# A change to a kernel

A Trainium2 kernel in raw Bass. Each change is traced through the code before it is run; then its result is given, and at the end why.

## The inputs

From the reference program:

~~~python
kernel_name = 'mk_early_fusion_d1_tok_img4096_r4_9c5c8c'
~~~

The reference program's inputs, by name, type and shape:

~~~text
x: float32 [16, 128, 64, 2]
txt: float32 [16, 77, 1024]
L0_tok_log_dt: float32 [128]
L0_tok_B: float32 [128, 64, 2]
L0_tok_inv_A_real: float32 [128, 64]
L0_tok_A_imag: float32 [128, 64]
L0_attn_Wqkv: float32 [1024, 1088]
L0_attn_Wo: float32 [1024, 1024]
L0_ffn_base_W: float32 [1024, 1024]
L0_ffn_base_b: float32 [1024]
L0_ffn_router_W: float32 [15, 1024]
L0_ffn_router_b: float32 [15]
L0_ffn_A: float32 [8, 16, 1024]
L0_ffn_B: float32 [8, 1024, 16]
L0_ffn_expert_map: int32 [15]
~~~

## The kernel

This version passes the check below. Parts that the changes do not touch are left out, as marked.

~~~python
import math
from contextlib import ExitStack
import numpy as np
import concourse.bass as bass
from concourse import mybir
F32, F32R, I32 = mybir.dt.float32, mybir.dt.float32r, mybir.dt.int32
ALU, ACT, AX = mybir.AluOpType, mybir.ActivationFunctionType, mybir.AxisListType
SEQS, CH, STATES = 16, 128, 64
TXT, DM = 77, 1024
S = CH + TXT
TOK = SEQS * S
HEADS, HD = 32, 32
KC = DM // 128
EXPERTS, RANK, ROUTES = 8, 16, 15
ER = EXPERTS * RANK
EPS = 1e-5
AH = DM // 128
ROUND = 1.5 * 2.0 ** 23
TWO_PI = 6.28318
HCH = 16
MIX_STEPS = CH // HCH
QRING = 3
PAIRS = SEQS // 2
PT = 2 * S
SLOTS = 9
BANKS = 3
GH = 8
UNITS = 8
TILES = [(0, 0, CH), (0, CH, TXT), (1, 0, CH), (1, CH, TXT)]
FULL = TOK // 128
REST = TOK - FULL * 128
ARW = 144
EARLY = 3
TILES_OUT = FULL + 1
LATER = TILES_OUT - EARLY
# ... lines 36 to 41 left out
def wait_apart(eng, sem, count, met, met_count=1):
# ... lines 43 to 48 left out
class Chain:
    def __init__(self, eng, sem, base=0, met=None):
        self.eng, self.sem, self.base, self.n, self.met = eng, sem, base, 0, met
    def issued(self, ins):
        self.n += 1
        ins.then_inc(self.sem, 1)
    def wait(self, apart=False):
        if apart:
            wait_apart(self.eng, self.sem, self.base + self.n, self.met)
        else:
            self.eng.wait_ge(self.sem, self.base + self.n)
    def done(self, ins, apart=False):
        self.n += 1
        ins.then_inc(self.sem, 1)
        if apart:
            wait_apart(self.eng, self.sem, self.base + self.n, self.met)
        else:
            self.eng.wait_ge(self.sem, self.base + self.n)
# ... lines 67 to 78 left out
def exp_exact(nc, link, y, x, n, r):
# ... lines 80 to 82 left out
    link(v.scalar_tensor_tensor(out=r, in0=n, scalar=-0.693359375, in1=x, op0=ALU.mult, op1=ALU.add))
    link(v.scalar_tensor_tensor(out=r, in0=n, scalar=0.693359375 - math.log(2.0), in1=r, op0=ALU.mult, op1=ALU.add))
    link(v.tensor_scalar(y, r, 1.0 / 5040, None, ALU.mult))
    for k in (6, 5, 4, 3, 2, 1):
        link(v.scalar_tensor_tensor(out=y, in0=y, scalar=1.0 / math.factorial(k), in1=r, op0=ALU.add, op1=ALU.mult))
    link(v.tensor_scalar(n.bitcast(I32), n, 2.0 ** 23, 127 * 2.0 ** 23, ALU.mult, ALU.add))
    link(v.scalar_tensor_tensor(out=y, in0=y, scalar=1.0, in1=n, op0=ALU.add, op1=ALU.mult))
def mixer_block(nc, ctx, io, W):
    def sb(name, shape, dt=F32):
        return ctx.enter_context(nc.sbuf_tensor(name, shape, dt))
    def sem(name):
        return ctx.enter_context(nc.semaphore(name))
# ... lines 95 to 110 stand in the diff
    re_ready, tanh_ready, base_turns = sem("re_ready"), sem("tanh_ready"), sem("base_turns")
    ph_ready, sin_ready, tab_ready = sem("ph_ready"), sem("sin_ready"), sem("tab_ready")
    frac_ready, wave_ready = sem("frac_ready"), sem("wave_ready")
    q_ready, x2_ready, x_ready = sem("q_ready"), sem("x2_ready"), sem("x_ready")
# ... lines 115 to 140 stand in the diff
                if k < KC:
                    sp.dma_start(stage[:, k % 2, :], io["Wqkv"][k * 128:(k + 1) * 128, 0:DM]).then_inc(w_loaded[k % 2], 64)
                else:
                    kv = stage[:, k % 2, :].rearrange("p (k m) -> p k m", m=128)
                    src = io["Wqkv"][:, DM:DM + 2 * HD].rearrange("(k p) m -> p k m", p=128)
                    for q in range(4):
                        sp.dma_start(kv[:, :, q * HD:(q + 1) * HD],
                                     src[:, :, (q // 3) * HD:(q // 3 + 1) * HD]).then_inc(w_loaded[k % 2], 16)
            load_piece(0)
            load_piece(1)
            sp.dma_start(io["h_dram"].rearrange("(c s) d -> c s d", s=S)[:, CH:S, :], io["txt"]).then_inc(txt_copied, 16)
            for step in range(MIX_STEPS):
                if step + 2 < PIECES:
                    load_piece(step + 2)
                if step == 1:
# ... lines 156 to 172 stand in the diff
            nc.scalar.activation(TH, RE, ACT.Tanh, scale=0.5).then_inc(tanh_ready, 1)
# ... lines 174 to 180 stand in the diff
            def wave(step):
                q = Q[:, step % QRING]
                act.wait_ge(frac_ready, step + 1)
                nc.scalar.activation(q, q, ACT.Sin, scale=-TWO_PI, bias=phase[:, 1:2]).then_inc(wave_ready, 1)
            def magnitudes(step):
                if step == 0:
                    act.wait_ge(ph_ready, 4)
                    nc.scalar.activation(tab[:, 3], tab[:, 3], ACT.Exp).then_inc(sin_ready, 1)
                else:
                    act.wait_ge(q_ready, step)
# ... lines 191 to 220 stand in the diff
            link, free = one.done, one.issued
            v = nc.vector
            dve.wait_ge(par_loaded, 16)
            exp_exact(nc, link, DT_ARE, LDT_IAR, PAIR0, PAIR1)
            link(v.tensor_scalar(ARE, ARE, -1.0, None, ALU.mult))
            v.tensor_tensor(RE, ARE, DT, ALU.mult).then_inc(re_ready, 1)
            link(v.tensor_tensor(TURNS, AIM, DT, ALU.mult))
            v.tensor_scalar(TURNS, TURNS, 1.0 / (2.0 * math.pi), None, ALU.mult).then_inc(base_turns, 1)
# ... lines 229 to 235 stand in the diff
                link(v.tensor_scalar(tab[:, i], tab[:, 0], phase[:, 2 * i:2 * i + 1], ROUND, ALU.add, ALU.add))
# ... lines 237 to 245 stand in the diff
                    dve.wait_ge(frac_ready, step)
                link(v.tensor_tensor(turn_b[:], TURNS[:, hs].unsqueeze(2).to_broadcast((128, HCH, 128)),
                                     bvals[:].unsqueeze(1).to_broadcast((128, HCH, 128)), ALU.mult))
                if step >= QRING:
# ... lines 250 to 257 stand in the diff
            link(v.tensor_tensor(T3, AIM, AIM, ALU.mult))
            link(v.tensor_tensor(T2, T2, T3, ALU.add))
            link(v.reciprocal(INV, T2))
            link(v.tensor_scalar(INV, INV, 2.0, None, ALU.mult))
            dve.wait_ge(tanh_ready, 1)
            link(v.tensor_scalar(T0, TH, -1.0, 1.0, ALU.mult, ALU.add))
            link(v.reciprocal(T0, T0))
# ... lines 265 to 278 left out
            link(v.tensor_tensor(T3, TH, INV, ALU.mult))
            free(v.tensor_tensor(T0, BRE, T2, ALU.mult))
            free(v.tensor_tensor(T1, BIM, T3, ALU.mult))
            free(v.tensor_tensor(TH, BRE, T3, ALU.mult))
            link(v.tensor_tensor(T4, BIM, T2, ALU.mult))
            free(v.tensor_tensor(DRE, T0, T1, ALU.subtract))
            link(v.tensor_tensor(DIM_, TH, T4, ALU.add))
# ... lines 286 to 292 stand in the diff
                free(v.tensor_tensor(ta, dre, t1, ALU.mult))
                free(v.tensor_tensor(tc, dim, t2, ALU.mult))
                free(v.tensor_tensor(td, dre, t2, ALU.mult))
                link(v.tensor_tensor(te, dim, t1, ALU.mult))
                free(v.tensor_tensor(G1[:, hs], ta, tc, ALU.subtract))
                v.scalar_tensor_tensor(out=G2[:, hs], in0=td, scalar=-1.0, in1=te, op0=ALU.mult, op1=ALU.subtract).then_inc(tab_ready, 1)
            dve.wait_ge(sin_ready, 5)
            tables(0, link, free)
            for step in range(MIX_STEPS):
                hs = slice(step * HCH, (step + 1) * HCH)
                if step + 1 < MIX_STEPS:
                    fraction(step + 1, link)
                if step >= 2:
                    dve.wait_ge(mix_done, (step - 1) * BANKS_STEP)
# ... lines 307 to 334 stand in the diff
                    if j % 4 == 3:
                        last.then_inc(mix_done, 1)
def attention_block(nc, ctx, io, W):
    def sb(name, shape, dt=F32):
        return ctx.enter_context(nc.sbuf_tensor(name, shape, dt))
    def pb(name, shape):
        return ctx.enter_context(nc.psum_tensor(name, shape, F32))
    def sem(name):
        return ctx.enter_context(nc.semaphore(name))
    ident = W["ident"]
# ... lines 345 to 347 left out
    stats, mv = sb("stats", [128, 4, 2, 6]), sb("mv", [128, 4, 2])
    rstd, rtmp, veps = sb("rstd", [128, 4]), sb("rtmp", [128, 4]), sb("veps", [128, 4])
# ... lines 350 to 358 left out
    P = sb("P", [128, 2, GH, CH + S])
    nmax, den, rden = (sb(n, [128, 2, 2, 2, 4]) for n in ("nmax", "den", "rden"))
    PTR = sb("PTR", [128, 2, GH, S + TXT])
# ... lines 362 to 367 left out
    const_loaded, const_ready = sem("att_const_loaded"), sem("att_const_ready")
    h_loaded = W["h_loaded"]
    chain = sem("att_dve_chain")
# ... lines 371 to 387 left out
    MAIN = [("q", 0), ("q", 1), ("q", 2), "kv", ("q", 3), ("q", 4), ("q", 5), ("q", 6), ("q", 7)]
    Q_SLOT = [MAIN.index(("q", k)) for k in range(KC)]
    KV_SLOT = MAIN.index("kv")
    MAIN_BANK = [0, 1, 0, 1, 0, 1, 0, 1, 2]
    VT_BANK = 2
    V_SLOT = 6
    LN_SLOT = SLOTS - 1
    LN_AT, LN_BANK, FIRST_BANK = [0, 1, 3, 4, 6, 8, 10, 12], [0, 1, 0, 1, 1, 1, 1, 1], [i % BANKS for i in range(KC)]
    def ln_chunk(slot, i, after):
        at = (slot - LN_SLOT) % SLOTS * GH + i - after
        return LN_AT.index(at) if at in LN_AT else None
# ... lines 399 to 416 left out
    def wo_piece(last, slot, i, after=0):
        turn = GH * slot + i - after + (GH * SLOTS if last is None else 0)
        return SPLIT_AT.index(turn) if last in (True, None) and turn in SPLIT_AT else None
    OUT_FROM, HALVES = 4, 2 * EARLY
# ... lines 421 to 423 left out
    def out_half(slot, i, after=0):
        at = GH * slot + i - OUT_FROM - after
# ... lines 426 to 452 left out
    with nc.Block() as block:
        @block.sync
        def _(sp):
            def load_h(p, s):
                c, t0, n = TILES[s]
                r0 = p * PT + (c * S + t0)
                sp.dma_start(ht[0:n, s, :], io["h_dram"][bass.ds(r0, n), :]).then_inc(h_loaded[s], 16)
            def stack_q(p, k):
                g, r = k // 2, k % 2
                wait_apart(sp, main_read, SLOTS * p + Q_SLOT[k] + 1, const_loaded, 32)
                wait_count(sp, scores_done, 64 * p + 16 * g - 16)
                for row, src in ((0, q_hi), (HD, q_hi), (2 * HD, q_lo)):
                    sp.dma_start(Qs[row:row + HD, g % 2, 4 * r:4 * r + 4, :].bitcast(F32),
                                 src[:, r, :].bitcast(F32)).then_inc(q_stacked[r], 16)
            def store_att(p, j):
                g, b = j // 2, j % 2
                sp.wait_ge(att_copied, 8 * p + j + 1)
                dst = io["att_dram"].rearrange("(k p) t -> p k t", p=128)[:, 2 * g:2 * g + 2, bass.ds(p * PT + b * S, S)]
                sp.dma_start(dst, att[:, b, :, :]).then_inc(att_stored[b], 16)
            def load_wo(n):
                if n >= WO_RING:
                    sp.wait_ge(wo_lo, 2 * (n - WO_RING + 1))
                if MAIN[n] == "kv":
# ... lines 476 to 482 stand in the diff
            def load_res(t):
                sp.dma_start(ht[:, RES_SLOT[t], :], io["h_dram"][t * 128:(t + 1) * 128, :]).then_inc(res_loaded[t], 16)
            def store_res(t):
                sp.wait_ge(half_read, 2 * t + 2)
                sp.dma_start(io["h_dram"][t * 128:(t + 1) * 128, :], ht[:, RES_SLOT[t], :]).then_inc(res_stored, 16)
# ... lines 488 to 537 left out
        def _(pe):
# ... lines 539 to 553 left out
            def turn(p, j, i):
# ... lines 555 to 557 left out
                bank, src = pt[i % 2], P[:, j % 2, i, :]
# ... lines 559 to 562 left out
            def values(p, j):
# ... lines 564 to 568 left out
                for q in range(4):
                    rows = slice(32 * q, 32 * q + 32)
                    nc.tensor.matmul(o[rows, 0:2 * S], V0[:, b, :], PT0[:, j % 2, q:q + 5:4, :], start=True, stop=False)
                for q in range(4):
                    rows = slice(32 * q, 32 * q + 32)
# ... lines 574 to 581 left out
            def turn_ln(p, i):
# ... lines 583 to 589 left out
                for s, (c, t0, n) in enumerate(TILES):
                    at = c * S + t0
# ... lines 592 to 621 left out
            def out_step(half, k):
# ... lines 623 to 632 left out
                cols = slice(512 * (half % 2), 512 * (half % 2) + 512)
# ... lines 634 to 660 left out
        def _(act):
            def exp_head(p, j, i):
                act.wait_ge(scores_biased, 64 * p + 8 * j + i + 1)
                for t, (rows, cols) in enumerate(((slice(0, CH), slice(0, CH)), (slice(0, TXT), slice(CH, CH + S)))):
                    at = (rows, j % 2, i // 4, t, slice(i % 4, i % 4 + 1))
# ... lines 666 to 676 left out
            def hi_part(p, slot):
                what, src = MAIN[slot], pr[MAIN_BANK[slot]]
# ... lines 679 to 719 left out
        def _(pool):
            def body(p, first, last):
                for slot, main, sj, tj, aj in slots(p, first, last):
                    for unit, half in ((tj, 1), (sj, 0)):
                        if unit is None:
                            continue
                        q, j = unit
                        pool.wait_ge(recip_done, 16 * q + 2 * j + half + 1)
                        for t, (n, cols) in enumerate(((CH, slice(0, CH)), (TXT, slice(CH, CH + S)))):
                            w = P[0:n, j % 2, 4 * half:4 * half + 4, cols]
                            r = rden[0:n, j % 2, half, t, :].unsqueeze(2).to_broadcast((n, 4, cols.stop - cols.start))
                            lastp = nc.gpsimd.tensor_tensor(w, w, r, ALU.mult)
                        lastp.then_inc(probs_ready, 1)
            nc.gpsimd.memset(Ks[:].bitcast(F32), 0.0).then_inc(rows_ready, 1)
            pool.wait_ge(rows_ready, 1)
            pool.wait_ge(const_loaded, 32)
            nc.gpsimd.tensor_copy(Ks[96:100], crow[96:100, 16:16 + 4 * (S + 1)].rearrange("p (v b t) -> p v b t", v=2, b=2)).then_inc(rows_ready, 1)
            nc.gpsimd.tensor_copy(Qs[96:100].rearrange("p s h t -> p (s h) t"),
                                  crow[96:100, 0:16].unsqueeze(2).to_broadcast((4, 16, PT))).then_inc(rows_ready, 1)
            visit(body)()
# ... lines 740 to 745 left out
        def _(dve):
# ... lines 747 to 761 left out
            def a_lo(t):
                dve.wait_ge(ta_hi, t + 1)
                v.tensor_tensor(aT[t % 2][1], W["at"][:, t % 2], aT[t % 2][0].bitcast(F32), ALU.subtract).then_inc(ta_lo, 1)
            def add_half(half):
                t, cols = half // 2, slice(512 * (half % 2), 512 * (half % 2) + 512)
                dve.wait_ge(half_done, half + 1)
                dve.wait_ge(res_loaded[t], 16)
                v.tensor_tensor(ht[:, RES_SLOT[t], cols], pr[half % BANKS][:, 0:512], ht[:, RES_SLOT[t], cols], ALU.add).then_inc(half_read, 1)
            def lo_ln(p, i):
                dve.wait_ge(ln_hi, KC * p + i + 1)
                v.tensor_tensor(xT[1][:, i, :], pr[banks_of(p)[i]][:, 0:PT], xT[0][:, i, :].bitcast(F32), ALU.subtract).then_inc(ln_read, 1)
            def lo_part(p, slot):
                what, src = MAIN[slot], pr[MAIN_BANK[slot]]
                dve.wait_ge(main_hi, SLOTS * p + slot + 1)
                if what == "kv":
                    rows = src[HD:2 * HD, 0:PT].rearrange("p (b t) -> p b t", b=2)
                    for var in range(2):
                        at = Ks[HD:2 * HD, var, :, 0:S]
                        lastv = v.tensor_tensor(at, rows, at.bitcast(F32), ALU.subtract)
                    lastv.then_inc(main_read, 1)
                else:
                    k = what[1]
                    v.scalar_tensor_tensor(out=q_lo[:, k % 2, :], in0=src[:, 0:PT], scalar=-SCALE,
                                           in1=q_hi[:, k % 2, :].bitcast(F32), op0=ALU.mult, op1=ALU.subtract).then_inc(main_read, 1)
            def copy_v(p):
                dve.wait_ge(vt_turned, p + 1)
                wait_count(dve, av_done, 8 * p)
                src = pr[VT_BANK][:, 0:128].rearrange("p (b t d) -> p b t d", b=2, t=2)
                v.tensor_copy(V0[:], src[:, :, 0, :])
                v.tensor_copy(V1[0:TXT], src[0:TXT, :, 1, :]).then_inc(vt_read, 1)
            def ln_stats(p, step, link):
                s, part = step // 3, step % 3
                n = TILES[s][2]
                if part == 0:
                    dve.wait_ge(h_loaded[s], 16 * (p + 1))
# ... lines 797 to 803 stand in the diff
                if step == 0:
                    link.issued(v.tensor_scalar(veps[:], mv[:, :, 1], EPS, None, ALU.add))
                else:
                    link.issued(rsqrt_step(nc, step - 1, rstd[:], veps[:], rtmp[:]))
            def ln_apply(p, s, link):
                n = TILES[s][2]
                if s == 0:
                    link.wait()
                v.tensor_scalar(ht[0:n, s, :], ht[0:n, s, :], mv[0:n, s, 0:1], rstd[0:n, s:s + 1],
                                ALU.subtract, ALU.mult).then_inc(xn_ready, 1)
            def body(p, first, last):
                link = Chain(dve, chain, CHAINS * (p + 1) if last is False else 0, const_ready)
                for slot, main, sj, tj, aj in slots(p, first, last):
                    for i in range(GH):
# ... lines 818 to 829 left out
                        if k is not None:
                            dve.wait_ge(wo_hi, k + 1)
                            hi, lo = (half_of(part_of(W[w], k // 2), k % 2) for w in ("wq_hi", "wq_lo"))
                            v.tensor_tensor(lo, half_of(wo_stage(k // 2), k % 2), hi.bitcast(F32), ALU.subtract).then_inc(wo_lo, 1)
# ... lines 834 to 850 left out
                                    ln_apply(p + 1, s, link)
                        turning = tj if i >= 4 else aj
                        if turning is not None:
                            copy_turned(*turning, (i + 4) % GH)
            v.memset(den[:], 1.0)
# ... lines 856 to 864 stand in the diff
            for step in range(RSQRT_LINKS + 1):
# ... lines 866 to 871 stand in the diff
def mlp_block(nc, ctx, io, W):
    def sb(name, shape, dt=F32):
        return ctx.enter_context(nc.sbuf_tensor(name, shape, dt))
    def pb(name):
        return ctx.enter_context(nc.psum_tensor(name, [128, 512], F32))
    def sem(name):
        return ctx.enter_context(nc.semaphore(name))
    ident = W["ident"]
    PIECES = KC + 2
    COLS = ARW + DM
    TURN_AT = 5
    CHUNKS = [(0, 390), (390, 780), (780, COLS)]
    w_hi, w_lo = sb("w2_hi", [128, KC, COLS], F32R), sb("w2_lo", [128, KC, COLS], F32R)
    def w2_part(w, k):
        if k < KC:
            return w[:, k, ARW:COLS]
        half = (k - KC) * KC // 2
# ... lines 889 to 892 left out
    def part(hi_lo, off, n, w):
        return [t[:, off:off + n * w].rearrange("p (k m) -> p k m", k=n) for t in hi_lo]
    early = (W["wq_hi"], W["wq_lo"])
    wo, wB = part(early, 0, KC, DM), part(early, KC * DM, 1, DM)
    w2 = (w_hi, w_lo)
    base_b, rout_b = W["ht"][:, 3, :], sb("rout_b", [128, ROUTES])
    emap, emapf, sel_map = sb("emap", [128, ROUTES], I32), sb("emapf", [128, ROUTES]), sb("sel_map", [128, EXPERTS, ROUTES])
    at, a_loaded = W["at"], W["a_loaded"]
    aT = [sb("aT_hi", [128, 2, KC, 128], F32R), sb("aT_lo", [128, 2, KC, 128], F32R)]
    h2, xn = W["ht"][:, 0:2, :], W["ht"][:, 2, :]
    xT = [sb("x2T_hi", [128, KC, 128], F32R), sb("x2T_lo", [128, KC, 128], F32R)]
    stats, mv, rstd, rtmp, veps = sb("stats2", [128, 2, 6]), sb("mv2", [128, 2]), sb("rstd2", [128, 1]), sb("rtmp2", [128, 1]), sb("veps2", [128, 1])
# ... lines 905 to 909 left out
    wo_ps, x_ps, base_ps = [pb("wo0"), pb("wo1")], [pb("x0"), pb("x1")], [pb(f"b{i}") for i in range(len(CHUNKS))]
    ar_ps, z_ps = base_ps[0], pb("zp")
    OUT_AT = [(max(lo, ARW) - lo, slice(max(lo, ARW) - ARW, hi - ARW)) for lo, hi in CHUNKS]
    const_loaded, w_loaded = sem("mlp_const_loaded"), [sem(f"w2_loaded{i}") for i in range(PIECES)]
    hi_split, lo_split = sem("w2_hi_done"), sem("w2_lo_done")
    r_loaded = [sem("r_loaded0"), sem("r_loaded1")]
    a_hi, a_lo, wo_done, wo_read = sem("a_hi"), sem("a_lo"), sem("wo_done"), sem("wo_read")
    x_ready, biased = sem("x2_ready"), sem("h2_biased")
# ... lines 918 to 920 left out
    base_done, first_read, out_ready, setup, chain = sem("base_done"), sem("b0_read"), sem("out_ready"), sem("mlp_setup"), sem("mlp_chain")
    out_stored = [sem("out_stored0"), sem("out_stored1")]
    def visit(eng, body):
        size = lambda u: 0 if u > FULL else (REST if u == LATER - 1 else 128)
        pairs = (LATER - 3) // 2
        for u in range(2):
            body(u, u % 2, u // 2, 128, 128, 128)
        with eng.Fori(1, pairs) as i:
            for par in range(2):
                body(i * 2 + par, par, i, 128, 128, 128)
        for u in range(2 * pairs, FULL + 1):
# ... lines 932 to 937 stand in the diff
        @block.sync
        def _(sp):
            def load_att(t, par, n):
# ... lines 941 to 947 stand in the diff
            for k in range(PIECES):
                sp.dma_start(raw(k), srcs[k]).then_inc(w_loaded[k], 16)
            load_res(1, 1, 128)
            sp.dma_start(base_b, io["base_b"].partition_broadcast(128)).then_inc(const_loaded, 16)
            sp.dma_start(rout_b[:], io["router_b"].partition_broadcast(128)).then_inc(const_loaded, 16)
            sp.dma_start(emap[:], io["expert_map"].partition_broadcast(128)).then_inc(const_loaded, 16)
# ... lines 954 to 962 stand in the diff
            sp.wait_ge(out_stored[0], 16 * ((FULL + 2) // 2))
            sp.wait_ge(out_stored[1], 16 * ((FULL + 1) // 2))
        @block.tensor
        def _(pe):
            def three(bank, n, lhs, w, cols, K, start=True, stop=True, between=None, between_at=KC // 2, reopen=False):
# ... lines 968 to 975 left out
            def turn_z(t, n):
                pe.wait_ge(z_ready, t + 1)
                nc.tensor.transpose(z_ps[:, 0:n], z[0:n, :], ident[0:n, 0:n]).then_inc(zT_done, 1)
            def attn_out(t, par, n, between=None):
                a = [w[:, par] for w in aT]
                pe.wait_ge(a_lo, t + 1)
# ... lines 982 to 985 left out
                three(wo_ps[1], n, a, wo, slice(512, 1024), KC).then_inc(wo_done, 1)
            def transpose_x(t, n, half):
                if half == 0:
                    pe.wait_ge(x_ready, t + 1)
# ... lines 990 to 993 left out
            def body(t, par, half_t, n, n1, n2):
# ... lines 995 to 1015 left out
                for i, (bank, (at_col, cols)) in enumerate(zip(base_ps, OUT_AT)):
                    three(bank[:, at_col:at_col + cols.stop - cols.start], n, zz, wB, cols, 1, start=False, reopen=(i == 0)).then_inc(base_done, 1)
# ... lines 1018 to 1023 left out
        def _(act):
            def x_hi(t, n):
                for half in range(2):
                    act.wait_ge(xT_done, 2 * t + half + 1)
                    src = x_ps[half][:, :].rearrange("p (q t) -> p q t", q=4)[:, :, 0:n]
                    nc.scalar.activation(xT[0][:, 4 * half:4 * half + 4, 0:n], src, ACT.Copy).then_inc(xT_hi, 1)
            def a_split(half_t, t, par, n):
                act.wait_ge(a_loaded[par], 16 * half_t + 16)
                wait_count(act, wo_done, t - 1)
                nc.scalar.activation(aT[0][:, par, :, 0:n], at[:, par, :, 0:n], ACT.Copy).then_inc(a_hi, 1)
            def body(t, par, half_t, n, n1, n2):
                act.wait_ge(logits_ready, t + 1)
                nc.scalar.activation(ex[0:n], lg[0:n], ACT.Exp, bias=nm[0:n, 0:1], accum_out=dn[0:n, 0:1]).then_inc(exp_ready, 1)
                act.wait_ge(zT_done, t + 1)
                nc.scalar.activation(zT[0][:, 0:n], z_ps[:, 0:n], ACT.Copy).then_inc(zT_hi, 1)
                if n2 and attends(t + 2):
                    a_split(half_t + 1, t + 2, par, n2)
                if n1:
                    x_hi(t + 1, n1)
            a_split(0, 0, 0, 128)
            a_split(0, 1, 1, 128)
            for k in range(PIECES):
                act.wait_ge(w_loaded[k], 16)
                nc.scalar.activation(w2_part(w_hi, k), raw(k), ACT.Copy).then_inc(hi_split, 1)
            x_hi(0, 128)
            visit(act, body)
        @block.gpsimd
# ... lines 1051 to 1057 stand in the diff
            pool.wait_ge(const_loaded, 48)
            add_bias(0, 0, 128)
            visit(pool, body)
        LINKS = (5 + RSQRT_LINKS) + 9
        @block.vector
        def _(dve):
            v = nc.vector
            def residual_ln(t, par, half_t, n, link):
                dve.wait_ge(r_loaded[par], 16 * half_t + 16)
                if attends(t):
                    dve.wait_ge(wo_done, t + 1)
# ... lines 1069 to 1081 stand in the diff
            def x_lo(t, n, half):
                dve.wait_ge(xT_hi, 2 * t + half + 1)
                src = x_ps[half][:, :].rearrange("p (q t) -> p q t", q=4)[:, :, 0:n]
                c = slice(4 * half, 4 * half + 4)
                v.tensor_tensor(xT[1][:, c, 0:n], src, xT[0][:, c, 0:n].bitcast(F32), ALU.subtract).then_inc(xT_lo, 1)
# ... lines 1087 to 1093 stand in the diff
                link.done(v.max(m8[0:n], lg[0:n]))
                v.tensor_scalar(nm[0:n], m8[0:n, 0:1], -1.0, None, ALU.mult).then_inc(logits_ready, 1)
                wait_apart(dve, exp_ready, t + 1, setup)
                link.done(v.max(e8[0:n], ex[0:n]), apart=True)
                link.done(v.match_replace(er[0:n], e8[0:n], ex[0:n], 0.0))
                link.done(v.tensor_tensor(er[0:n], ex[0:n], er[0:n], ALU.subtract))
                link.done(v.tensor_tensor(wsel[0:n], er[0:n].unsqueeze(1).to_broadcast((n, EXPERTS, ROUTES)), sel_map[0:n], ALU.mult))
# ... lines 1101 to 1107 left out
            def body(t, par, half_t, n, n1, n2):
# ... lines 1109 to 1115 left out
                v.tensor_tensor(zT[1][:, 0:n], z_ps[:, 0:n], zT[0][:, 0:n].bitcast(F32), ALU.subtract).then_inc(zT_lo, 1)
# ... lines 1117 to 1120 left out
                dve.wait_ge(biased, t + 1)
# ... lines 1122 to 1144 left out
def build(nc, io):
    with ExitStack() as whole:
        W = {"ident": whole.enter_context(nc.sbuf_tensor("ident", [128, 128], F32))}
        W["ht"] = whole.enter_context(nc.sbuf_tensor("ht", [128, 4, DM], F32))
        W["h_loaded"] = [whole.enter_context(nc.semaphore(f"h_loaded{i}")) for i in range(4)]
        for n in ("wq_hi", "wq_lo"):
            W[n] = whole.enter_context(nc.sbuf_tensor(n, [128, (KC + 1) * DM], F32R))
        with ExitStack() as ctx:
            mixer_block(nc, ctx, io, W)
        W["at"] = whole.enter_context(nc.sbuf_tensor("at", [128, 2, KC, 128], F32))
        W["a_loaded"] = [whole.enter_context(nc.semaphore(f"a_loaded{i}")) for i in range(2)]
# ... lines 1156 to 1159 left out
def constants():
# ... lines 1161 to 1165 left out
    rows = np.zeros((4, 16 + 4 * (S + 1)), f)
# ... lines 1167 to 1190 left out
def kernel(**inputs):
# ... lines 1192 to 1196 left out
    arw[:, 0:ER] = g["L0_ffn_A"].reshape(ER, DM).T
    arw[:, ER:ER + ROUTES] = g["L0_ffn_router_W"].T
    laid = {
        "x_re": x[..., 0].transpose(2, 1, 0),
        "x_im": x[..., 1].transpose(2, 1, 0),
        "txt": g["txt"],
# ... lines 1203 to 1209 stand in the diff
        "ARW": arw.reshape(KC, 128, 144).transpose(1, 0, 2),
        "BT": g["L0_ffn_B"].transpose(0, 2, 1).reshape(ER, DM),
        "expert_map": g["L0_ffn_expert_map"],
        **constants(),
    }
    nc = bacc.Bacc("TRN2", target_bir_lowering=False, num_devices=1)
    arrays, io = {}, {}
    for name, a in laid.items():
        a = np.ascontiguousarray(a)
        arrays[f"in_{name}"] = a
        io[name] = nc.dram_tensor(f"in_{name}", a.shape, mybir.dt.from_np(a.dtype), kind="ExternalInput").ap()
    io["h_dram"] = nc.dram_tensor("h_dram", (TOK, DM), F32, kind="Internal").ap()
    io["att_dram"] = nc.dram_tensor("att_dram", (DM, TOK), F32, kind="Internal").ap()
    io["base_dram"] = nc.dram_tensor("base_dram", (DM, DM), F32, kind="Internal").ap()
    io["arw_dram"] = nc.dram_tensor("arw_dram", (128, KC, ARW), F32, kind="Internal").ap()
    io["out"] = nc.dram_tensor("out_0", (TOK, DM), F32, kind="ExternalOutput").ap()
# ... lines 1226 to 1228 left out
~~~

## The check

Each version is built for the chip and then run in the instruction-level simulator with its race detector on. The run must end, and the outputs must be finite and agree with the reference within bounds. A version can fail by a data race, a semaphore race, a deadlock, NaN or inf, wrong values, a read of memory that it has not written, or a refusal by the build. The simulator fills memory that was never written with NaN and refuses most reads of bytes that still belong to an earlier tile.

## Change 1, to the kernel above

~~~diff
--- before.py
+++ after.py
@@ -95,16 +95,17 @@
     xre, xim = sb("xre", [128, CH, SEQS]), sb("xim", [128, CH, SEQS])
     par = sb("par", [128, 5, CH])
     bvals, avals, phase = sb("bvals", [128, 128]), sb("avals", [128, AH]), sb("phase", [128, 6])
-    small = sb("small", [128, 16, CH])
+    small = sb("small", [128, 6, CH])
     tab = sb("tab", [128, 4, CH, AH])
     turn_b, mag_b = (W["ht"][:, 2 * i:2 * i + 2, :].rearrange("p s d -> p (s d)").rearrange("p (h b) -> p h b", h=HCH) for i in range(2))
     Q = sb("Q", [128, QRING, HCH, 128])
     X, X2 = sb("X", [128, 2, HCH, AH, SEQS]), sb("X2", [128, 2, HCH, AH, SEQS])
-    Y = sb("Y", [128, HCH, 128])
+    Y = sb("Y", [128, 2, HCH, 128])
     stage = sb("w_stage", [128, 2, DM])
     BANKS_STEP = HCH // 4
     ps = [ctx.enter_context(nc.psum_tensor(f"mix_ps{i}", [128, 4, 128], F32)) for i in range(2 * BANKS_STEP)]
-    par_loaded, loaded, txt_copied = sem("par_loaded"), sem("mix_loaded"), sem("txt_copied")
+    par_loaded, steps_loaded, x_loaded = sem("par_loaded"), sem("steps_loaded"), sem("x_loaded")
+    ident_loaded, txt_copied = sem("ident_loaded"), sem("txt_copied")
     w_loaded = [sem("w_loaded0"), sem("w_loaded1")]
     w_hi, w_lo = sem("w_hi"), sem("w_lo")
     chain, mag_ready = sem("mix_dve_chain"), sem("mag_ready")
@@ -115,26 +116,29 @@
     mix_done, y_copied = sem("mix_done"), sem("y_copied")
     y_stored, w2_copied = sem("y_stored"), sem("w2_copied")
     LDT_IAR, BRE, BIM, AIM = par[:, 0:2], par[:, 2], par[:, 3], par[:, 4]
-    DT, ARE, RE, TURNS, TH, F_D, SIN1, SIN2, T0, T1, T2, T3, DRE, DIM_, INV, T4 = (small[:, i] for i in range(16))
-    DT_ARE, PAIR0, PAIR1 = small[:, 0:2], small[:, 8:10], small[:, 10:12]
+    DT, ARE, RE, TURNS, DRE, DIM_ = (small[:, i] for i in range(6))
+    early = X2[:, 1].rearrange("p h a c -> p (h a c)")[:, 0:10 * CH].rearrange("p (i h) -> p i h", h=CH)
+    TH, F_D, SIN1, SIN2, T0, T1, T2, T3, INV, T4 = (early[:, i] for i in range(10))
+    DT_ARE, PAIR0, PAIR1 = small[:, 0:2], early[:, 4:6], early[:, 6:8]
     G1, G2 = tab[:, 0], tab[:, 3]
     PIECES = KC + 1
     h_rows = io["h_dram"].rearrange("(c s) (a b) -> a c s b", s=S, b=128)
     def piece(dst, k):
         return dst[:, k * DM:(k + 1) * DM]
     STORED_STEP = 16 * AH
-    LOADS = 8
+    STEPS_LOADS, X_LOADS = 3, 4
+    LAST, QUARTERS = MIX_STEPS - 1, 4
     with nc.Block() as block:
         @block.sync
         def _(sp):
             halves = (slice(0, 64), slice(64, 128))
             sp.dma_start(par[:], io["par"]).then_inc(par_loaded, 16)
             for dst, name in ((bvals, "bvals"), (avals, "avals"), (phase, "phase")):
-                sp.dma_start(dst[:], io[name]).then_inc(loaded, 16)
+                sp.dma_start(dst[:], io[name]).then_inc(steps_loaded, 16)
             for dst, name in ((xre, "x_re"), (xim, "x_im")):
                 for half in halves:
-                    sp.dma_start(dst[half], io[name]).then_inc(loaded, 16)
-            sp.dma_start(W["ident"][:], io["ident"]).then_inc(loaded, 16)
+                    sp.dma_start(dst[half], io[name]).then_inc(x_loaded, 16)
+            sp.dma_start(W["ident"][:], io["ident"]).then_inc(ident_loaded, 16)
             def load_piece(k):
                 if k >= 2:
                     sp.wait_ge(w_lo, k - 1)
@@ -156,17 +160,18 @@
                     for dst, name in (("base_dram", "base_WT"), ("arw_dram", "ARW")):
                         sp.dma_start(io[dst], io[name]).then_inc(w2_copied, 16)
                 if step == MIX_STEPS - 1:
-                    sp.wait_ge(q_ready, MIX_STEPS)
+                    sp.wait_ge(q_ready, LAST + QUARTERS)
                     for c in range(2):
                         sp.dma_start(W["ht"][0:TXT, 2 * c + 1, :], io["txt"][c]).then_inc(W["h_loaded"][2 * c + 1], 16)
                 sp.wait_ge(y_copied, step + 1)
-                for a in range(AH):
-                    sp.dma_start(h_rows[a][:, step * HCH:(step + 1) * HCH, :], Y[a * SEQS:(a + 1) * SEQS]).then_inc(y_stored, 16)
+                for a in range(AH if step < LAST else AH // 2):
+                    sp.dma_start(h_rows[a][:, step * HCH:(step + 1) * HCH, :], Y[a * SEQS:(a + 1) * SEQS, step % 2]).then_inc(y_stored, 16)
             sp.wait_ge(y_stored, STORED_STEP * MIX_STEPS)
             for c in range(2):
                 sp.dma_start(W["ht"][0:CH, 2 * c, :], io["h_dram"][c * S:c * S + CH, :]).then_inc(W["h_loaded"][2 * c], 16)
             sp.wait_ge(txt_copied, 16)
             sp.wait_ge(w2_copied, 32)
+            sp.wait_ge(ident_loaded, 16)
         @block.scalar
         def _(act):
             act.wait_ge(re_ready, 1)
@@ -174,7 +179,7 @@
             act.wait_ge(ph_ready, 1)
             nc.scalar.activation(SIN1, F_D, ACT.Sin, scale=-TWO_PI / 2).then_inc(sin_ready, 1)
             nc.scalar.activation(SIN2, F_D, ACT.Sin, scale=-TWO_PI).then_inc(sin_ready, 1)
-            act.wait_ge(loaded, 16 * LOADS)
+            act.wait_ge(steps_loaded, 16 * STEPS_LOADS)
             for i in (1, 2):
                 act.wait_ge(ph_ready, 1 + i)
                 nc.scalar.activation(tab[:, i], tab[:, i], ACT.Sin, scale=-TWO_PI, bias=phase[:, 2 * i + 1:2 * i + 2]).then_inc(sin_ready, 1)
@@ -191,30 +196,35 @@
                 for j in range(HCH):
                     h = step * HCH + j
                     last = nc.scalar.activation(mag_b[:, j, :], bvals[:], ACT.Exp, scale=RE[:, h:h + 1])
-                last.then_inc(mag_ready, 1)
+                    if j == HCH - 1 or (step == LAST and j % 4 == 3):
+                        last.then_inc(mag_ready, 1)
+            def hi_piece(k):
+                act.wait_ge(w_loaded[k % 2], 64 * (k // 2 + 1))
+                nc.scalar.activation(piece(W["wq_hi"], k), stage[:, k % 2, :], ACT.Copy).then_inc(w_hi, 1)
             def copy_out(step):
-                if step == 0:
+                if step == 1:
                     act.wait_ge(tab_ready, 2)
-                else:
-                    act.wait_ge(y_stored, STORED_STEP * step)
+                elif step >= 2:
+                    act.wait_ge(y_stored, STORED_STEP * (step - 1))
                 for q in range(BANKS_STEP):
                     act.wait_ge(mix_done, step * BANKS_STEP + q + 1)
-                    last = nc.scalar.activation(Y[:, 4 * q:4 * q + 4, :], ps[step % 2 * BANKS_STEP + q][:], ACT.Copy)
+                    last = nc.scalar.activation(Y[:, step % 2, 4 * q:4 * q + 4, :], ps[step % 2 * BANKS_STEP + q][:], ACT.Copy)
                 last.then_inc(y_copied, 1)
             for step in range(MIX_STEPS):
-                for part in ((wave, magnitudes), (magnitudes, wave))[step % 2]:
+                if step == LAST:
+                    hi_piece(PIECES - 1)
+                for part in ((wave, magnitudes) if step % 2 == 0 or step == LAST else (magnitudes, wave)):
                     part(step)
+                if step == 0:
+                    hi_piece(0)
+                if step < LAST:
+                    hi_piece(step + 1)
                 if step >= 1:
                     copy_out(step - 1)
-            copy_out(MIX_STEPS - 1)
-        @block.gpsimd
-        def _(pool):
-            def lo_piece(k):
-                pool.wait_ge(w_hi, k + 1)
-                nc.gpsimd.tensor_tensor(piece(W["wq_lo"], k), stage[:, k % 2, :], piece(W["wq_hi"], k).bitcast(F32), ALU.subtract).then_inc(w_lo, 1)
-            for k in range(PIECES):
-                lo_piece(k)
-            pool.wait_ge(w_lo, PIECES)
+            copy_out(LAST)
+            act.wait_ge(y_copied, MIX_STEPS)
+            for a in range(AH // 2, AH):
+                act.dma_start(h_rows[a][:, LAST * HCH:CH, :], Y[a * SEQS:(a + 1) * SEQS, LAST % 2]).then_inc(y_stored, 16)
         @block.vector
         def _(dve):
             one = Chain(dve, chain)
@@ -229,7 +239,7 @@
             dve.wait_ge(base_turns, 1)
             link(v.tensor_scalar(F_D, TURNS, ROUND, None, ALU.add))
             v.scalar_tensor_tensor(out=F_D, in0=F_D, scalar=ROUND, in1=TURNS, op0=ALU.subtract, op1=ALU.subtract).then_inc(ph_ready, 1)
-            dve.wait_ge(loaded, 16 * LOADS)
+            dve.wait_ge(steps_loaded, 16 * STEPS_LOADS)
             tb, ab = TURNS.unsqueeze(2).to_broadcast((128, CH, AH)), avals[:].unsqueeze(1).to_broadcast((128, CH, AH))
             link(v.tensor_tensor(tab[:, 0], tb, ab, ALU.mult))
             for i in (1, 2):
@@ -237,9 +247,9 @@
                 v.scalar_tensor_tensor(out=tab[:, i], in0=tab[:, i], scalar=ROUND, in1=tab[:, 0], op0=ALU.subtract, op1=ALU.subtract).then_inc(ph_ready, 1)
             dve.wait_ge(re_ready, 1)
             v.tensor_tensor(tab[:, 3], RE.unsqueeze(2).to_broadcast((128, CH, AH)), ab, ALU.mult).then_inc(ph_ready, 1)
-            def hi_piece(k):
-                dve.wait_ge(w_loaded[k % 2], 64 * (k // 2 + 1))
-                v.tensor_copy(piece(W["wq_hi"], k), stage[:, k % 2, :]).then_inc(w_hi, 1)
+            def lo_piece(k):
+                dve.wait_ge(w_hi, k + 1)
+                v.tensor_tensor(piece(W["wq_lo"], k), stage[:, k % 2, :], piece(W["wq_hi"], k).bitcast(F32), ALU.subtract).then_inc(w_lo, 1)
             def fraction(step, link):
                 hs = slice(step * HCH, (step + 1) * HCH)
                 if step >= 1:
@@ -250,8 +260,6 @@
                     dve.wait_ge(mix_done, (step - QRING + 1) * BANKS_STEP)
                 q = Q[:, step % QRING]
                 link(v.tensor_scalar(q, turn_b[:], phase[:, 0:1], ROUND, ALU.add, ALU.add))
-                if step >= 1:
-                    hi_piece(step - 1)
                 v.scalar_tensor_tensor(out=q, in0=q, scalar=ROUND, in1=turn_b[:], op0=ALU.subtract, op1=ALU.subtract).then_inc(frac_ready, 1)
             fraction(0, link)
             free(v.tensor_tensor(T2, ARE, ARE, ALU.mult))
@@ -286,7 +294,7 @@
             def tables(part, link, free):
                 hs = slice(part * CH // 2, (part + 1) * CH // 2)
                 t1, t2, t3 = tab[:, 1, hs], tab[:, 2, hs], tab[:, 3, hs]
-                ta, tc, td, te = (Y[:].rearrange("p h b -> p (h b)")[:, i * 512:(i + 1) * 512].rearrange("p (h a) -> p h a", a=AH) for i in range(4))
+                ta, tc, td, te = (Y[:, 1].rearrange("p h b -> p (h b)")[:, i * 512:(i + 1) * 512].rearrange("p (h a) -> p h a", a=AH) for i in range(4))
                 dre, dim = (z[:, hs].unsqueeze(2).to_broadcast((128, CH // 2, AH)) for z in (DRE, DIM_))
                 free(v.tensor_tensor(t1, t1, t3, ALU.mult))
                 link(v.tensor_tensor(t2, t2, t3, ALU.mult))
@@ -307,28 +315,35 @@
                 dve.wait_ge(tab_ready, 1 if step < MIX_STEPS // 2 else 2)
                 if step == 0:
                     one.wait()
+                    dve.wait_ge(x_loaded, 16 * X_LOADS)
                 v.tensor_tensor(X[:, step % 2], xre[:, hs].unsqueeze(2).to_broadcast((128, HCH, AH, SEQS)),
                                 G1[:, hs].unsqueeze(3).to_broadcast((128, HCH, AH, SEQS)), ALU.mult).then_inc(x_ready, 1)
                 v.tensor_tensor(X2[:, step % 2], xim[:, hs].unsqueeze(2).to_broadcast((128, HCH, AH, SEQS)),
                                 G2[:, hs].unsqueeze(3).to_broadcast((128, HCH, AH, SEQS)), ALU.mult).then_inc(x2_ready, 1)
+                lo_piece(step)
+                if step == LAST:
+                    lo_piece(PIECES - 1)
                 dve.wait_ge(wave_ready, step + 1)
-                dve.wait_ge(mag_ready, step + 1)
-                v.tensor_tensor(Q[:, step % QRING], Q[:, step % QRING], mag_b[:], ALU.mult).then_inc(q_ready, 1)
+                for r in range(QUARTERS if step == LAST else 1):
+                    part = slice(4 * r, 4 * r + 4) if step == LAST else slice(0, HCH)
+                    dve.wait_ge(mag_ready, step + r + 1)
+                    v.tensor_tensor(Q[:, step % QRING, part], Q[:, step % QRING, part], mag_b[:, part], ALU.mult).then_inc(q_ready, 1)
                 if step == 0:
                     tables(1, link, free)
                     one.wait()
-            for k in range(MIX_STEPS - 1, PIECES):
-                hi_piece(k)
         @block.tensor
         def _(pe):
             for step in range(MIX_STEPS):
                 pe.wait_ge(x_ready, step + 1)
                 pe.wait_ge(x2_ready, step + 1)
-                pe.wait_ge(q_ready, step + 1)
+                if step < LAST:
+                    pe.wait_ge(q_ready, step + 1)
                 if step >= 2:
                     pe.wait_ge(y_copied, step - 1)
                 for j in range(HCH):
                     out = ps[step % 2 * BANKS_STEP + j // 4][:, j % 4, :]
+                    if step == LAST and j % 4 == 0:
+                        pe.wait_ge(q_ready, step + j // 4 + 1)
                     for x, first in ((X, True), (X2, False)):
                         last = nc.tensor.matmul(out, x[:, step % 2, j].rearrange("p a c -> p (a c)"),
                                                 Q[:, step % QRING, j, :], start=first, stop=not first)
@@ -476,7 +491,7 @@
                     src = io["BT"].rearrange("p (k m) -> p k m", k=KC)
                 else:
                     j = MAIN[n][1]
-                    src = io["Wo"].rearrange("(k p) m -> p k m", p=128)[:, :, 128 * j:128 * j + 128]
+                    src = io["Wo"][j]
                 sp.dma_start(wo_stage(n), src).then_inc(wo_loaded[n], 16)
             def load_at(t, par, done):
                 sp.dma_start(W["at"][:, par], io["att_dram"].rearrange("(k p) t -> p k t", p=128)[:, :, t * 128:(t + 1) * 128]).then_inc(done, 16)
@@ -797,7 +812,7 @@
                 if part < 2:
                     link.issued(v.bn_stats(stats[0:n, s, part, :], ht[0:n, s, 512 * part:512 * part + 512]))
                 else:
-                    link.wait(apart=True)
+                    link.wait(apart=link.met is not None)
                     link.issued(v.bn_aggr(mv[0:n, s, :], stats[0:n, s].rearrange("p a b -> p (a b)")))
             def ln_rstd(step, link):
                 link.wait()
@@ -856,9 +871,7 @@
             v.memset(mv[:], 1.0)
             for bank in pt:
                 v.memset(bank[:, 0:S + TXT], 0.0)
-            dve.wait_ge(const_loaded, 32)
-            link = Chain(dve, chain, met=const_ready)
-            v.memset(PTR[:, 0, 0, 0:1], 0.0).then_inc(const_ready, 1)
+            link = Chain(dve, chain)
             for s in (1, 3, 0, 2):
                 for part in range(3):
                     ln_stats(0, 3 * s + part, link)
@@ -866,6 +879,8 @@
                 ln_rstd(step, link)
             for s in range(4):
                 ln_apply(0, s, link)
+            dve.wait_ge(const_loaded, 32)
+            v.memset(PTR[:, 0, 0, 0:1], 0.0).then_inc(const_ready, 1)
             for i in range(KC):
                 lo_ln(0, i)
             visit(body)()
@@ -932,6 +947,10 @@
             body(u, u % 2, u // 2, size(u), size(u + 1), size(u + 2))
     def attends(u):
         return not isinstance(u, int) or u < LATER
+    def rows(u, par):
+        if attends(u) or u == FULL:
+            return h2[:, par, :]
+        return at[:, u % 2].rearrange("p k t -> p (k t)")
     def row0(u):
         return ((u + EARLY) if attends(u) else (u - LATER)) * 128
     with nc.Block() as block:
@@ -941,7 +960,7 @@
                 wait_count(sp, a_lo, t - 1)
                 sp.dma_start(at[:, par, :, 0:n], io["att_dram"].rearrange("(k p) t -> p k t", p=128)[:, :, bass.ds(row0(t), n)]).then_inc(a_loaded[par], 16)
             def load_res(t, par, n):
-                sp.dma_start(h2[0:n, par, :], io["h_dram"][bass.ds(row0(t), n), :]).then_inc(r_loaded[par], 16)
+                sp.dma_start(rows(t, par)[0:n, :], io["h_dram"][bass.ds(row0(t), n), :]).then_inc(r_loaded[par], 16)
             srcs = [io["base_dram"][k * 128:(k + 1) * 128, :] for k in range(KC)]
             srcs += [io["arw_dram"][:, k * KC // 2:(k + 1) * KC // 2, :] for k in range(2)]
             load_res(0, 0, 128)
@@ -954,9 +973,15 @@
             def body(t, par, half_t, n, n1, n2):
                 if n2 and attends(t + 2):
                     load_att(t + 2, par, n2)
+                if n2 and not attends(t + 2):
+                    if t + 2 == FULL:
+                        sp.wait_ge(out_stored[par], 16 * half_t)
+                    else:
+                        sp.wait_ge(a_lo, t + 1)
+                    load_res(t + 2, par, n2)
                 sp.wait_ge(out_ready, t + 1)
-                sp.dma_start(io["out"][bass.ds(row0(t), n), :], h2[0:n, par, :]).then_inc(out_stored[par], 16)
-                if n2:
+                sp.dma_start(io["out"][bass.ds(row0(t), n), :], rows(t, par)[0:n, :]).then_inc(out_stored[par], 16)
+                if n2 and attends(t + 2):
                     sp.wait_ge(out_stored[par], 16 * half_t + 16)
                     load_res(t + 2, par, n2)
             visit(sp, body)
@@ -1051,7 +1076,7 @@
         def _(pool):
             def add_bias(t, par, n):
                 pool.wait_ge(x_ready, t + 1)
-                nc.gpsimd.tensor_tensor(h2[0:n, par, :], h2[0:n, par, :], base_b[0:n, :], ALU.add).then_inc(biased, 1)
+                nc.gpsimd.tensor_tensor(rows(t, par)[0:n, :], rows(t, par)[0:n, :], base_b[0:n, :], ALU.add).then_inc(biased, 1)
             def body(t, par, half_t, n, n1, n2):
                 if n1:
                     add_bias(t + 1, 1 - par, n1)
@@ -1069,13 +1094,14 @@
                     link.done(v.tensor_tensor(h2[0:n, par, 0:512], wo_ps[0][0:n, :], h2[0:n, par, 0:512], ALU.add))
                     v.tensor_tensor(h2[0:n, par, 512:1024], wo_ps[1][0:n, :], h2[0:n, par, 512:1024], ALU.add).then_inc(wo_read, 1)
                     dve.wait_ge(wo_read, t + 1)
-                link.done(v.bn_stats(stats[0:n, 0, :], h2[0:n, par, 0:512]))
-                link.done(v.bn_stats(stats[0:n, 1, :], h2[0:n, par, 512:1024]), apart=True)
+                x = rows(t, par)
+                link.done(v.bn_stats(stats[0:n, 0, :], x[0:n, 0:512]))
+                link.done(v.bn_stats(stats[0:n, 1, :], x[0:n, 512:1024]), apart=True)
                 link.done(v.bn_aggr(mv[0:n, :], stats[0:n].rearrange("p a b -> p (a b)")))
                 link.done(v.tensor_scalar(veps[0:n], mv[0:n, 1:2], EPS, None, ALU.add))
                 rsqrt_newton(nc, link.done, rstd[0:n], veps[0:n], rtmp[0:n])
                 wait_count(dve, xT_done, 2 * t)
-                v.tensor_scalar(xn[0:n, :], h2[0:n, par, :], mv[0:n, 0:1], rstd[0:n, 0:1], ALU.subtract, ALU.mult).then_inc(x_ready, 1)
+                v.tensor_scalar(xn[0:n, :], x[0:n, :], mv[0:n, 0:1], rstd[0:n, 0:1], ALU.subtract, ALU.mult).then_inc(x_ready, 1)
             def att_lo(t, par, n):
                 dve.wait_ge(a_hi, t + 1)
                 v.tensor_tensor(aT[1][:, par, :, 0:n], at[:, par, :, 0:n], aT[0][:, par, :, 0:n].bitcast(F32), ALU.subtract).then_inc(a_lo, 1)
@@ -1087,7 +1113,8 @@
             def add_base(t, par, n, i):
                 at_col, cols = OUT_AT[i]
                 dve.wait_ge(base_done, 3 * t + i + 1)
-                return v.tensor_tensor(h2[0:n, par, cols], base_ps[i][0:n, at_col:at_col + cols.stop - cols.start], h2[0:n, par, cols], ALU.add)
+                x = rows(t, par)[0:n, cols]
+                return v.tensor_tensor(x, base_ps[i][0:n, at_col:at_col + cols.stop - cols.start], x, ALU.add)
             def router(t, n, link):
                 dve.wait_ge(ar_done, t + 1)
                 link.done(v.tensor_tensor(lg[0:n], ar_ps[0:n, ER:ER + ROUTES], rout_b[0:n], ALU.add), apart=True)
@@ -1203,7 +1230,7 @@
         "par": np.concatenate([np.stack([np.broadcast_to(g["L0_tok_log_dt"], (64, CH)), g["L0_tok_inv_A_real"].T,
                                          g["L0_tok_B"][..., 0].T, g["L0_tok_B"][..., 1].T, g["L0_tok_A_imag"].T], 1)] * 2, 0),
         "Wqkv": np.concatenate([wqkv[:, 0:DM].reshape(DM, KC, 4, HD).transpose(0, 1, 3, 2).reshape(DM, DM), wqkv[:, DM:]], 1),
-        "Wo": g["L0_attn_Wo"],
+        "Wo": g["L0_attn_Wo"].reshape(KC, 128, KC, 128).transpose(2, 1, 0, 3),
         "base_WT": g["L0_ffn_base_W"].T,
         "base_b": g["L0_ffn_base_b"],
         "router_b": g["L0_ffn_router_b"],
~~~

### Trace

1. Hunks in the diff's order.
 - Mixer buffers: `small` goes from 16 to 6 planes. The ten temporaries move into `X2[:, 1]` as `early`. `Y` gains a second slot. `loaded` becomes `steps_loaded`, `x_loaded` and `ident_loaded`.
 - SP: the stores read `Y[..., step % 2]`. The last step stores only a = 0..3 from SP. The text load waits `q_ready` 11.
 - ACT: `hi_piece` moves here, `copy_out` gets new `y_stored` counts, `mag_ready` is split in quarters at the last step, and ACT issues the last four stores.
 - Pool block removed; `lo_piece` moves to DVE; `Q` is scaled in quarters at the last step; PE waits per quarter.
 - Attention: `Wo` is laid out per j, the `const_loaded` wait is moved later, and `apart` depends on `met`.
 - MLP: tiles 23 and 24 live in `at` through `rows`, and their loads are issued earlier.

2. `early` takes 10*128 = 1280 floats of the 2048 in one slot of `X2` (16*8*16). Does `PAIR0` still name T0 and T1? Indices 4:6 are T0, T1 and 6:8 are T2, T3, as the old 8:10 and 10:12 were. First overwrite: the step 1 `X2[:, 1]` write on DVE. Before it, `dve.wait_ge(sin_ready, 5)` covers the ACT reads of F_D, and the `link` on DIM_ waits a chain count that includes the free DRE op. `tables` reads only DRE and DIM_, which stay in `small`. Closed.

3. The split loads. ACT and DVE wait 16*3 on `steps_loaded`, whose three DMAs are bvals, avals and phase. `x_loaded` has four DMAs, waited at 64 before the first X. `ident_loaded` is waited at the end by SP. These waits are for whole totals, so closed.

4. Weight pieces. Can the moved split deadlock? `load_piece(k)` waits `w_lo` k-1. ACT runs pieces 0 and 1 in step 0, then `step + 1` each step, and piece 8 at the start of step 7. Piece 2 is loaded in SP step 0 after `w_lo` 1, from DVE `lo_piece(0)` in step 0. Piece 7 is loaded at SP step 5, needing `w_lo` 6 from DVE step 5 and `y_copied` 5 from ACT step 5, both earlier than ACT's step 6 wait. Piece 8 is loaded at SP step 6, after `y_copied` 6 from `copy_out(5)` in ACT step 6. `w_loaded[0]` reaches 64*5 with pieces 0, 2, 4, 6, 8. Each load on a parity follows full consumption of the previous one there, so its count is unambiguous. No cycle.

5. Last step in quarters. `mag_ready` stands at 7 after step 6, then goes to 8, 9, 10, 11; DVE waits 7 + r + 1. `q_ready` goes from 7 to 11; PE waits 7 + j//4 + 1 = 8..11; SP waits 11. At that count `mag_b` in `ht[:, 2:4]` has been read and `turn_b` was read earlier, so the text load into planes 1 and 3 is ordered.

6. `tables` now uses `Y[:, 1]`, 4*512 = 2048 floats. `copy_out(0)` writes slot 0, which the tables do not use. `copy_out(1)` writes slot 1 after `tab_ready` 2, the wait that previously guarded the single buffer. Its G2 op is the last reader on the DVE queue. Closed.

7. The stores. `copy_out(step)` for step >= 2 has `act.wait_ge(y_stored, STORED_STEP * (step - 1))`, with STORED_STEP = 16*8 = 128. Question: when ACT waits for 128 in `copy_out(2)`, which increments can be pending?
 - SP step 0: `y_copied` 1, then eight stores from `Y` slot 0, each adding 16 to `y_stored`.
 - ACT `copy_out(1)` waits only `tab_ready` and `mix_done`, so it does not wait for those stores; it raises `y_copied` to 2.
 - SP step 1: `load_piece(3)` waits `w_lo`, then `sp.wait_ge(y_copied, 2)`, then eight stores from slot 1, again on `y_stored`. No wait on `y_stored` stands between SP's two groups; SP's first such wait follows the loop.
 - ACT `copy_out(2)` waits 128 and then overwrites slot 0. Up to sixteen DMAs, 256 counts, can have been issued by then.

8. Does the order of issue close it? The Trainium skill's DMA page says that completion is not FIFO per issuing engine, and that two in-flight DMAs sharing a semaphore can meet a wait with the later one's increments; it asks for one semaphore per in-flight slot. On that statement alone, 128 could be made of seven step 0 stores and one step 1 store, or of partial increments. ACT would then write `Y[:, 0]` while a step 0 store still reads it. The previous version escaped this: its `copy_out(step)` waited for every store issued so far, 128*step, before the next group could exist.

9. A middle trip: `copy_out(5)` waits 128*4 = 512. Stores of steps 0..3 make 512, and step 4's eight may already be issued after `y_copied` 5. The same question arises. At the last trip, `copy_out(7)` waits 768 while step 6's stores can be running. The final waits, 1024 on SP, name the full total, including the four from ACT, so they are sound. Other rings here use a semaphore per slot (`w_loaded[k % 2]`, `att_stored[b]`, `out_stored[par]`); `y_stored` does not.

10. Attention. `Wo` reshaped (k, p, j, m) and transposed to (j, p, k, m) gives `io["Wo"][j]` as [p, k, m], matching the old slice. With `met` None, `link.wait(apart=False)` is a plain wait on the chain, which covers the stats ops. `const_ready` is still raised once, before `visit`.

11. MLP. FULL = 25, LATER = 23; tiles 23 and 24 use `at[:, 1]` and `at[:, 0]`, tile 25 uses `h2[:, 1]`. At t = 21 the load of 23 waits `a_lo` 22, the last reader of tile 21 in `at[:, 1]`. At t = 22 the load of 24 waits `a_lo` 23. At t = 23 the load of 25 waits `out_stored[1]` 16*11, the odd tiles 1..21. Those counts fit. Whether an earlier `r_loaded[par]` increment could still be pending depends on the DVE body, left out.

12. Weighing: values, shapes and orders close elsewhere on the printed lines. What this trace leaves open is the `y_stored` wait in `copy_out` from step 2 on: it shares its semaphore with the next step's stores, with an overwrite of `Y` behind it. If that wait is ambiguous, it comes first, and the data race follows from it, so the forecast is a semaphore race.

Verdict before the run: it fails with a semaphore race (chance of passing: 11 in 100).

### Result

The version passed the check. It also gave the right result on a Trainium2 chip.

## Why change 1 passed

A near version failed with a data race:

~~~text
RaceCondition: Single-core race (core 0)
WRITE(at) without proper synchronization with prior op READ(at) which is DVE instruction #4034, but this WRITE is only synchronized with DVE instructions through #4033. The current op is SDMA packets on HWDGE queue of SP (qSPDynamicHW) engines 0,1,2,3,4,5,6,7,8,9,10,11,12,13,14,15 (#474 on engine 0).
Prior Instruction I-16865 : DVE BNStats wait:S[r_loaded1]>=192 out=[dt.float32@stats2_set:[[12, 128], [1, 6]]] in=[dt.float32@at_set+1024:[[2048, 128], [1, 512]]]  update:S[mlp_chain]++1
[cut]
~~~

From that version to this one:

~~~diff
--- before.py
+++ after.py
@@ -951,5 +951,5 @@
         if attends(u) or u == FULL:
             return h2[:, par, :]
-        return at[:, (u + 1) % 2 if u == LATER + 1 else u % 2].rearrange("p k t -> p (k t)")
+        return at[:, u % 2].rearrange("p k t -> p (k t)")
     def row0(u):
         return ((u + EARLY) if attends(u) else (u - LATER)) * 128
~~~

The place that the near version broke is where the late MLP tiles sit. TOK = 16*205 = 3280, so FULL = 25 and LATER = 23. Tiles 23 and 24 use `at`; tile 25 uses `h2[:, 1]`.

`return at[:, u % 2].rearrange("p k t -> p (k t)")` puts tile 23 in slot 1 and tile 24 in slot 0. SP loads 24 in body 22, after `sp.wait_ge(a_lo, t + 1)`, that is `a_lo` 23. That count ends the reads of tile 22, the slot's previous occupant. It says nothing of tile 23, which DVE may still be reading in slot 1. Tile 23's own load likewise waits `a_lo` 22, for tile 21 in slot 1.

The near version sent tile 24 to slot (24+1)%2 = 1. Its message fits: the prior op is BNStats at `at_set+1024`, the start of slot 1 (8*128 = 1024), behind `r_loaded1` >= 192 = 16*12, tile 23's load. The message does not name the tile of the SP write, but in the printed code tile 24's load is the only SP write to `at` after tile 23's load.

The deciding rule comes from the code: a slot may be refilled by a DMA only after a wait or an explicit drain that covers its own last compute reader.

The trace in hindsight. Step 12 and the verdict went wrong as a forecast, built on steps 7 to 9. Those steps quoted `act.wait_ge(y_stored, STORED_STEP * (step - 1))` and counted the issued stores correctly: at the wait for 128, step 1's stores are issued on the same semaphore; but they left out `hi_piece(4)`, which ACT runs first and which waits for a piece that SP loads behind those stores. It was assumed without checking that the race detector must reject this; it accepted the version.

Why it did is not shown. Likely it credits the wait in `hi_piece`: the weight piece waited for is loaded on the SP queue behind those stores, on all 16 engines. The DMA skill page fits this: engines finish independently and a later DMA's increments can fill a count, but each engine's increment lands only after that engine's earlier writes. One correct chip run would not by itself settle such a hazard; no failing run of it is shown.

Step 11 reached the place that mattered and gave the right slots and counts, though it named 23 and 24 without weighing that pairing as the riskiest. Printed code shows it: `load_res(t + 2, par, n2)` behind `a_lo` is safe only because slot parity matches the tile waited for.

To carry over. When late tiles are moved into a buffer that earlier tiles used, compute each tile's slot and check that the wait before its load names the last reader of that same slot. Keep a hazard that a skill page gives for the chip apart from a forecast of what this race detector reports.
